# A change to a kernel

A Trainium2 kernel in Tile. Each change is traced through the code before it is run; then its result is given, and at the end why.

## The inputs

The reference program's inputs, by name, type and shape:

~~~text
x: float32 [8, 112, 256]
ctx_512: float32 [8, 375, 128]
L0_attn_Wih_q: float32 [1024, 256]
L0_attn_Whh_q: float32 [1024, 256]
L0_attn_b_q: float32 [1024]
L0_attn_Wih_k: float32 [1024, 256]
L0_attn_Whh_k: float32 [1024, 256]
L0_attn_b_k: float32 [1024]
L0_attn_Wq1: float32 [64, 256]
L0_attn_bq1: float32 [64]
L0_attn_Wq2: float32 [1024, 64]
L0_attn_bq2: float32 [1024]
L0_attn_Wk1: float32 [64, 256]
L0_attn_bk1: float32 [64]
L0_attn_Wk2: float32 [256, 64]
L0_attn_bk2: float32 [256]
L0_attn_Wv: float32 [256, 256]
L0_attn_bv: float32 [256]
L0_attn_Wo: float32 [256, 1024]
L0_xattn_Wq: float32 [256, 256]
L0_xattn_bq: float32 [256]
L0_xattn_Wk: float32 [128, 256]
L0_xattn_bk: float32 [256]
L0_xattn_Wv: float32 [128, 256]
L0_xattn_bv: float32 [256]
L0_ffn_w_gate: int32 [768, 256]
L0_ffn_w_up: int32 [768, 256]
L0_ffn_w_down: int32 [256, 768]
L1_attn_Wq: float32 [256, 256]
L1_attn_bq: float32 [256]
L1_attn_Wk: float32 [256, 256]
L1_attn_bk: float32 [256]
L1_attn_Wv: float32 [256, 256]
L1_attn_bv: float32 [256]
L1_attn_Wo: float32 [256, 256]
L1_attn_bo: float32 [256]
L1_xattn_Wq: float32 [256, 256]
L1_xattn_bq: float32 [256]
L1_xattn_Wk: float32 [128, 256]
L1_xattn_bk: float32 [256]
L1_xattn_Wv: float32 [128, 256]
L1_xattn_bv: float32 [256]
L1_xattn_Wo: float32 [256, 256]
L1_xattn_bo: float32 [256]
L1_ffn_gate_w: float32 [9, 256]
L1_ffn_dyn_gate_w: float32 [8, 128, 256]
L1_ffn_dyn_up_w: float32 [8, 128, 256]
L1_ffn_dyn_down_w: float32 [8, 256, 128]
L1_ffn_sh_gate_w: float32 [1, 512, 256]
L1_ffn_sh_up_w: float32 [1, 512, 256]
L1_ffn_sh_down_w: float32 [1, 256, 512]
L2_attn_Wq: float32 [256, 1024]
L2_attn_Wk: float32 [256, 512]
L2_attn_Wv: float32 [256, 512]
L2_attn_Wo: float32 [1024, 256]
L2_xattn_ln1_g: float32 [256]
L2_xattn_ln1_b: float32 [256]
L2_xattn_ln2_g: float32 [256]
L2_xattn_ln2_b: float32 [256]
L2_xattn_a1_wq: float32 [16, 256, 32]
L2_xattn_a1_wk: float32 [16, 256, 32]
L2_xattn_a1_wv: float32 [16, 256, 32]
L2_xattn_a1_li1_w: float32 [512, 256]
L2_xattn_a1_li1_b: float32 [256]
L2_xattn_a1_lnx_g: float32 [256]
L2_xattn_a1_lnx_b: float32 [256]
L2_xattn_a1_lny_g: float32 [256]
L2_xattn_a1_lny_b: float32 [256]
L2_xattn_a1_ln3_g: float32 [256]
L2_xattn_a1_ln3_b: float32 [256]
L2_xattn_a1_li2_w: float32 [256, 1024]
L2_xattn_a1_li2_b: float32 [1024]
L2_xattn_a1_li3_w: float32 [1024, 256]
L2_xattn_a1_li3_b: float32 [256]
L2_xattn_a2_wq: float32 [16, 256, 32]
L2_xattn_a2_wk: float32 [16, 128, 32]
L2_xattn_a2_wv: float32 [16, 128, 32]
L2_xattn_a2_li1_w: float32 [512, 256]
L2_xattn_a2_li1_b: float32 [256]
L2_xattn_a2_lnx_g: float32 [256]
L2_xattn_a2_lnx_b: float32 [256]
L2_xattn_a2_lny_g: float32 [128]
L2_xattn_a2_lny_b: float32 [128]
L2_xattn_a2_ln3_g: float32 [256]
L2_xattn_a2_ln3_b: float32 [256]
L2_xattn_a2_li2_w: float32 [256, 1024]
L2_xattn_a2_li2_b: float32 [1024]
L2_xattn_a2_li3_w: float32 [1024, 256]
L2_xattn_a2_li3_b: float32 [256]
L2_ffn_w1_w: float32 [1024, 256]
L2_ffn_w1_s: float32 [1024]
L2_ffn_w2_w: float32 [1024, 256]
L2_ffn_w2_s: float32 [1024]
L2_ffn_h1_w: float32 [1024, 1024]
L2_ffn_h1_s: float32 [1024]
L2_ffn_h2_w: float32 [1024, 1024]
L2_ffn_h2_s: float32 [1024]
L2_ffn_w3_w: float32 [256, 1024]
L2_ffn_w3_s: float32 [256]
L3_attn_Wp: float32 [256, 40]
L3_attn_bp: float32 [40]
L3_attn_Wv: float32 [256, 256]
L3_attn_Wo: float32 [256, 256]
L3_xattn_Wq: float32 [256, 256]
L3_xattn_Wkv: float32 [512, 128]
L3_xattn_Wo: float32 [256, 256]
L3_ffn_gate_w: float32 [1024, 256]
L3_ffn_up_w: float32 [1024, 256]
L3_ffn_down_w: float32 [256, 1024]
L3_ffn_s_in: float32 [1]
L3_ffn_s_in_down: float32 [1]
~~~

## The kernel

This version passes the check below. Parts that the changes do not touch are left out, as marked.

~~~python
from contextlib import ExitStack
import numpy as np
import concourse.bass as bass
import concourse.tile as tile
from concourse import bass_isa, mybir
from concourse._compat import with_exitstack
F32 = mybir.dt.float32
I32 = mybir.dt.int32
BF16 = mybir.dt.bfloat16
AF = mybir.ActivationFunctionType
ALU = mybir.AluOpType
AX = mybir.AxisListType
ET = mybir.EngineType
PSUM = bass.MemoryType.PSUM
P = 128
# ... lines 16 to 20 left out
COLS = 2048
# ... lines 22 to 52 left out
def _weights(inp):
# ... lines 54 to 111 left out
    for j in range(3):
        cols = slice(512 * j, 512 * j + 512)
        blobs.append([(f"l1f_gate{j}", _fm(gate[:, cols])), (f"l1f_up{j}", _fm(up[:, cols]))])
    for j in range(2):
        blobs.append([(f"l1f_down{j}", _fm(down[768 * j : 768 * j + 768]))])
# ... lines 117 to 156 left out
    for n in ("h1", "h2"):
        for j in range(4):
            blobs.append([(f"l2f_{n}_{j}", _fm(f(f"{n}_w")[256 * j : 256 * j + 256].T))])
    blobs.append([("l2f_w3", _fm(f("w3_w").T))])
    v2 = [(f"l2f_{n}_s", _col(f(f"{n}_s"))) for n in ("w1", "w2", "h1", "h2")]
    for pf in ("a1", "a2"):
        for n in ("lnx_g", "lnx_b", "lny_g", "lny_b", "ln3_g", "ln3_b", "li2_b"):
            v2.append((f"{pf}_{n}", _col(xa(f"{pf}_{n}"))))
# ... lines 165 to 180 left out
    raw = [_fm(f("gate_w")), _fm(f("up_w")), _fm(f("down_w"))]
# ... lines 182 to 186 left out
    return blobs, ints, raw, v0 + v1 + v2 + v3
# ... lines 188 to 220 left out
def _lay(parts, cols=None):
# ... lines 222 to 231 left out
def _pack(inp):
    blobs, ints, raw, vec = _weights(inp)
    laid = [_lay(b, COLS) for b in blobs]
    where = {n: (i, *w) for i, (_, ws, _) in enumerate(laid) for n, w in ws.items()}
    v, vw, _ = _lay(vec)
    c, cw, _ = _lay(_constants())
    arrays = {
# ... lines 239 to 243 left out
        "in_wq": np.stack(raw),
# ... lines 245 to 248 left out
class _Ring:
# ... lines 250 to 253 left out
    def load(self):
        while len(self.tiles) < min(len(self.used), self.dead + NBUF):
            i = len(self.tiles)
            t = self.pool.tile([P, COLS], F32, tag="w", name=f"w{i}")
            n = self.used[i]
            self.nc.sync.dma_start(t[:, :n], self.src[i, :, :n])
            self.tiles.append(t)
# ... lines 261 to 264 left out
        i, at, rows, cols = self.where[name]
# ... lines 266 to 268 left out
class _Kernel:
    def __init__(self, ctx, tc, args, plan):
        self.tc, self.nc, self.args = tc, tc.nc, args
# ... lines 272 to 279 left out
        nc.sync.dma_start(self.x[:S], args["in_x"].rearrange("b s d -> s b d"))
        nv, ncst = args["in_vec"].shape[1], args["in_const"].shape[1]
        self.cst = pool.tile([P, ncst], F32, tag="cst", name="cst")
        nc.sync.dma_start(self.cst, args["in_const"])
        self.vec = pool.tile([P, nv], F32, tag="vec", name="vec")
        nc.sync.dma_start(self.vec, args["in_vec"])
        self.w = _Ring(nc, ring, args["in_w"], where, used)
        self.ctxT = pool.tile([P, NB * CTX], F32, tag="ctxT", name="ctxT")
        nc.scalar.dma_start(self.ctxT, args["in_ctxT"])
# ... lines 289 to 292 left out
        at, rows, cols = self.cw[name]
# ... lines 294 to 297 left out
    def t(self, pool, shape, tag, dt=F32):
        self.n += 1
        return pool.tile(shape, dt, tag=tag, name=f"{tag}_{self.n}")
# ... lines 301 to 306 left out
    def mm(self, out, pairs):
        for i, (lhsT, rhs) in enumerate(pairs):
# ... lines 309 to 336 left out
    def transposed(self, src, ps, evac, halves=(0, 1), tag="tr"):
        for half in halves:
            for kc in range(2):
                evac(self.turned(src, ps, kc, half, tag), kc, half)
    def ln_T(self, ps, half=None, tag="tr"):
        for h in (0, 1) if half is None else (half,):
            bs = slice(h * HB, (h + 1) * HB)
            self.normalise(self.x[:, bs, :], self.xn[:, bs, :], n=HB)
            for kc in range(2):
                self.cp(self.xnT[:, kc, h * HT : (h + 1) * HT], self.turned(self.xn, ps, kc, h, tag))
    def turned(self, src, ps, kc, half, tag="tr"):
        tp = self.t(ps, [P, 512], tag)
        for j in range(HB):
            self.nc.tensor.transpose(
                tp[:, j * S : (j + 1) * S],
                src[:S, half * HB + j, kc * P : (kc + 1) * P],
                self.ident[:S, :S],
            )
        return tp[:, :HT]
# ... lines 356 to 358 left out
    def add_to_x(self, b, ps, row=None):
# ... lines 360 to 363 left out
    def softmax_rows(self, sc, work, heads, scale, mask=None):
# ... lines 365 to 371 left out
        nc.vector.tensor_reduce(mx, src, AX.X, ALU.max)
# ... lines 373 to 375 left out
    def heads_T(self, e, work, ps, heads, mask=None):
        nc = self.nc
        tp = self.t(ps, [P, 512], "tr")
# ... lines 379 to 387 left out
    def scores(self, ps, qk):
        sc = self.t(ps, [P, 512], "sc")
        for j, (q, k) in enumerate(qk):
# ... lines 391 to 405 left out
    def project(self, ps, b, o_T, wo):
        out = self.t(ps, [P, 512], "mm")[:S, :D]
        self.mm(out, [(o, wo[:, c, :]) for c, o in enumerate(o_T)])
        return out
    def self_psum(self, ctx):
        return ctx.enter_context(self.tc.tile_pool(name="ps_self", bufs=2, space=PSUM))
    def l0_attn(self):
        nc, tc, w = self.nc, self.tc, self.w
        with ExitStack() as outer:
# ... lines 415 to 417 left out
            with tc.tile_pool(name="ps_l0a", bufs=2, space=PSUM) as ps:
# ... lines 419 to 425 left out
                for b in range(NB):
                    pm = self.t(ps, [P, 512], "mm")[:S, :D]
                    self.mm(pm, [(x, wv[:, k, :]) for k, x in enumerate(self.tokens(b))])
# ... lines 429 to 450 left out
    def lstm(self, hs, xs, ps0):
# ... lines 452 to 457 left out
        with tc.tile_pool(name="ps_lstm", bufs=2, space=PSUM) as ps, tc.tile_pool(
            name="lstm", bufs=2
        ) as work, tc.tile_pool(name="lstm_c", bufs=1) as cpool:
            xw = self.t(cpool, [P, 2, S // 16, 1024], "xw")
            cell = [self.t(cpool, [P, 64], f"cell{l}") for l in range(2)]
            def inputs(m, l, half):
# ... lines 464 to 466 left out
                self.mm(pm, [(x, wih[l][:, k, cols]) for k, x in enumerate(steps)])
# ... lines 468 to 484 left out
            gs = [from_inputs(0, l) for l in range(2)]
            hT = [None, None]
            for t in range(S):
                for l in range(2):
                    g = gs[l]
# ... lines 490 to 500 left out
                    if t + 1 < S:
                        gs[l] = from_inputs(t + 1, l)
# ... lines 503 to 522 left out
    def l0_attend(self, hs, vv):
        nc, tc, w = self.nc, self.tc, self.w
        wo = w("l0a_wo", 8)
        with ExitStack() as ctx:
# ... lines 527 to 529 left out
            for half in range(2):
                bs = slice(half * HB, (half + 1) * HB)
                hid = []
                for l, name in ((0, "q"), (1, "k")):
# ... lines 534 to 541 left out
                    hid.append(h)
# ... lines 543 to 579 left out
    def l0_xattn(self):
        nc, tc, w = self.nc, self.tc, self.w
        with ExitStack() as ctx:
# ... lines 583 to 586 left out
            wq, wk, wv = w("l0x_wq", 2), w("l0x_wk"), w("l0x_wv")
            bv = w("l0x_bv")
            qT = self.t(acts, [P, 2, T], "qT")
            for half in range(2):
                cols = slice(half * HT, (half + 1) * HT)
                for c in range(2):
                    pm = self.t(ps, [P, 512], "mm")[:, :HT]
                    self.mm(pm, [(wq[:, k, c * P : (c + 1) * P], self.xnT[:, k, cols]) for k in range(2)])
                    nc.vector.tensor_scalar(qT[:, c, cols], pm, self.v("l0x_bq", c), None, ALU.add)
            for b in range(NB):
# ... lines 597 to 608 left out
                self.mm(sc, [(q, kT[:, c, :]) for c, q in enumerate(self.tokens(b, qT))])
                nm = self.t(self.small, [P, 1], "nm")[:S]
                nc.vector.tensor_reduce(nm, sc, AX.X, ALU.max, negate=True)
# ... lines 612 to 614 left out
                nc.vector.tensor_reduce(su, e, AX.X, ALU.add)
# ... lines 616 to 625 left out
        tp = self.t(ps, [P, 512], "tr")
# ... lines 627 to 633 left out
    def l0_ffn(self):
        nc, tc = self.nc, self.tc
        with ExitStack() as ctx:
# ... lines 637 to 640 left out
            for i in range(3):
                wi = self.t(wp, [P, 1536], f"wi{i}", I32)
                nc.gpsimd.dma_start(wi, self.args["in_wint"][i])
                wf = self.t(wp, [P, 1536], f"wf{i}")
                nc.vector.tensor_scalar(wf, wi, 1.0 / 127.0, None, ALU.mult)
                ws.append(wf)
# ... lines 647 to 657 left out
    def gate_up(self, ps, wg, wu, cols, half):
        gu = self.t(ps, [P, 2, 512], "gu")
        toks = slice(half * HT, (half + 1) * HT)
        for i, m in enumerate((wg, wu)):
            self.mm(gu[:, i, :HT], [(m[:, k, cols], self.xnT[:, k, toks]) for k in range(2)])
        return gu
    def ffn_out(self, ps, hT, wd, half):
        for j in range(HB):
            pm = self.t(ps, [P, 512], "mm")[:S, :D]
            self.mm(pm, [(hT[:, c, j * S : (j + 1) * S], m) for c, m in enumerate(wd)])
# ... lines 668 to 675 left out
    def shifts(self, sc, nm, at):
        for j in range(4):
            self.nc.vector.tensor_reduce(nm[:S, :, j, at], sc[j], AX.X, ALU.max, negate=True)
    def chunks_T(self, ps, src):
        tp = self.t(ps, [P, 512], "tr")
# ... lines 681 to 694 left out
    def l1_attn(self):
        nc, tc, w = self.nc, self.tc, self.w
        wq, wk, wv, wo = w("l1a_wq", 2), w("l1a_wk", 2), w("l1a_wv", 2), w("l1a_wo", 4)
        bv, bo = w("l1a_bv").rearrange("p (h d) -> p h d", h=16), w("l1a_bo")
        with ExitStack() as ctx:
# ... lines 700 to 711 left out
            def query_key(half, c, which):
                cols = slice(half * HT, (half + 1) * HT)
                out, m, name, scale = ((qT, wq, "q", 0.25), (kT, wk, "k", 1.0))[which]
# ... lines 715 to 717 left out
            def value(b):
                pm = self.t(ps, [P, 512], "mm")[:S, :D]
                self.mm(pm, [(x, wv[:, k, :]) for k, x in enumerate(self.tokens(b))])
# ... lines 721 to 732 left out
            def exponent(b):
# ... lines 734 to 737 left out
                for j in range(4):
                    eT = self.t(work, [P, 4, S], f"eT{j}")[:S]
                    nc.scalar.activation(eT, sT[j], AF.Exp)
                    eTs[b].append(eT)
# ... lines 742 to 792 left out
    def cross(self, name, cT, qsrc, wq, wk, wv, wo, hd, scale, finish, ctx, bq=None, bk=None, bv=None):
# ... lines 794 to 797 left out
        ps = ctx.enter_context(tc.tile_pool(name=f"ps_{name}", bufs=2, space=PSUM))
# ... lines 799 to 823 left out
        def query(half, c):
            cols = slice(half * HT, (half + 1) * HT)
            pm = self.t(ps1, [P, 512], "mm")[:, :HT]
            self.mm(pm, [(wq[:, k, c * P : (c + 1) * P], self.xnT[:, k, cols]) for k in range(2)])
# ... lines 828 to 832 left out
        def score(b, c):
            toks = slice(b * S, (b + 1) * S)
            es[b, c] = [self.t(ps4, [P, 512], "sc")[:S, :CTX] for _ in range(4)]
            for j, sc in enumerate(es[b, c]):
                r = slice(32 * j, 32 * j + hd)
                self.mm(sc, [(qT[r, c, toks], keys[b][r, c, :])])
        def exponent(b, c):
            if c == 0:
                sums[b] = self.t(self.small, [P, 16], "xsu")[:S]
            for j, sc in enumerate(es[b, c]):
                nm = self.t(self.small, [P, 1], f"xnm{j}")[:S]
                nc.vector.tensor_reduce(nm, sc, AX.X, ALU.max, negate=True)
# ... lines 845 to 904 left out
        with tc.manual_schedule(engines={ET.PE, ET.DVE, ET.Activation}):
            score(0, 0)
            exponent(0, 0)
            for n, (b, c) in enumerate(steps):
# ... lines 909 to 979 left out
    def route(self, ps, pool):
# ... lines 981 to 983 left out
        for b in range(NB):
            self.mm(pl[:, b, :], [(x, rt[:, k, :]) for k, x in enumerate(self.tokens(b))])
# ... lines 986 to 997 left out
        nc.vector.tensor_reduce(m, dyn, AX.X, ALU.max)
        tt(pr, dyn, bc(m), ALU.subtract)
        nc.scalar.activation(pr, pr, AF.Exp)
        nc.vector.tensor_reduce(su, pr, AX.X, ALU.add)
# ... lines 1002 to 1011 left out
        left, ab, rw = t3("left"), t3("ab"), t3("rw")
# ... lines 1013 to 1015 left out
        for r in range(4):
            top, sel, best, fac, num = t2("top"), t3("sel"), t2("best"), t3("fac"), t3("num")
            nc.vector.tensor_reduce(top, left, AX.X, ALU.max)
            tt(sel, left, bc(top), ALU.is_equal)
            tt(sel, sel, first, ALU.mult)
            nc.vector.tensor_reduce(best, sel, AX.X, ALU.max)
# ... lines 1022 to 1034 left out
            nc.vector.tensor_reduce(mu, ex, AX.X, ALU.add)
# ... lines 1036 to 1046 left out
        nc.vector.tensor_reduce(su, rw, AX.X, ALU.add)
        nc.vector.reciprocal(su, su)
        tt(rw, rw, bc(su), ALU.mult)
        mk, before = t3("mk", 9), t3("before")
# ... lines 1051 to 1065 left out
        nc.vector.tensor_reduce(m, ml, AX.X, ALU.max)
        tt(ml, ml, bc(m, 9), ALU.subtract)
        nc.scalar.activation(ml, ml, AF.Exp)
        nc.vector.tensor_reduce(su, ml, AX.X, ALU.add)
        nc.vector.reciprocal(su, su)
        tt(ml, ml, bc(su, 9), ALU.mult)
        nc.vector.tensor_reduce(su, ml[:, :, 0:8], AX.X, ALU.add)
# ... lines 1073 to 1075 left out
    def l2_attn(self):
        nc, tc, w = self.nc, self.tc, self.w
        wq, wk, wv, wo = w("l2a_wq", 2), w("l2a_wk", 2), w("l2a_wv", 2), w("l2a_wo", 8)
        scale = float(1.0 / np.sqrt(np.float32(128)))
        cos, sin = (self.c(n)[:, None, :].to_broadcast([P, HB, S]) for n in ("cos", "sin"))
        with ExitStack() as ctx:
# ... lines 1082 to 1085 left out
            for half in range(2):
# ... lines 1087 to 1089 left out
                for out, m, n in ((qT, wq, 8), (kT, wk, 4)):
# ... lines 1091 to 1103 left out
                for j in range(HB):
# ... lines 1105 to 1108 left out
                    self.mm(pm, [(x, wv[:, k, :]) for k, x in enumerate(self.tokens(b))])
                    self.cp(vb[:S], pm.rearrange("p (h d) -> p h d", h=4))
                    o = self.t(work, [P, 8, P], "o")
                    for g in range(2):
# ... lines 1113 to 1118 left out
                        for i, h in enumerate(hs):
# ... lines 1120 to 1126 left out
    def row_sums(self, e, heads):
        ri = self.t(self.small, [P, 4], "rsum")[:S, :heads]
        self.nc.vector.tensor_reduce(ri, e, AX.X, ALU.add)
# ... lines 1130 to 1168 left out
    def a1_attend(self, x1, xo):
        nc, tc, w = self.nc, self.tc, self.w
        wq, wk, wv, li1 = w("a1_wq", 2), w("a1_wk", 2), w("a1_wv", 2), w("a1_li1", 4)
        scale = float(32**-0.5)
        ones, gt = self.c("ones"), self.c("gt")
        with ExitStack() as ctx:
# ... lines 1175 to 1186 left out
            def query_key(half, c, which):
                cols = slice(half * HT, (half + 1) * HT)
                out, m, src = ((qT, wq, self.xnT), (kT, wk, ynT))[which]
# ... lines 1190 to 1193 left out
            def value(b):
                vbs[b] = self.t(work, [P, 16, 32], "vb")
                pm = self.t(ps1, [P, 512], "mm")[:S]
                self.mm(pm, [(y, wv[:, k, :]) for k, y in enumerate(self.tokens(b, ynT))])
# ... lines 1198 to 1206 left out
            def exponent(b):
# ... lines 1208 to 1220 left out
                for j in range(4):
# ... lines 1222 to 1225 left out
                    eTs[b].append(eT)
                    mTs[b].append(mT)
            def denominators(b):
                su = self.t(ps1, [P, 512], "su")[:, : 4 * S]
                for j, eT in enumerate(eTs.pop(b)):
# ... lines 1231 to 1250 left out
            with tc.manual_schedule(engines={ET.PE, ET.DVE, ET.Activation}):
                for b in range(NB):
                    score(b)
                    if b < 4:
                        query_key(1, b, 0)
                    if b > 0:
                        denominators(b - 1)
                    if b > 1:
                        result(b - 2)
                    shifted(b)
                    if b < 4:
                        query_key(1, b, 1)
                    exponent(b)
                    if b > 0:
                        attend(b - 1)
                    if b + 1 < NB:
                        value(b + 1)
                denominators(NB - 1)
                result(NB - 2)
                attend(NB - 1)
                result(NB - 1)
    def a2_attend(self, x1, xo):
        nc, tc, w = self.nc, self.tc, self.w
        li1 = w("a2_li1", 4)
        with ExitStack() as ctx:
            keep = ctx.enter_context(tc.tile_pool(name="a2", bufs=1))
            yT = self.t(keep, [P, NB * CTX], "yT")
            with tc.tile_pool(name="a2_c", bufs=1) as pool, tc.tile_pool(
                name="ps_a2c", bufs=2, space=PSUM
            ) as ps:
                cx = self.t(pool, [P, NB * NCH, DC], "cx")
                nc.gpsimd.dma_start(cx[:CH], self.args["in_ctx"].rearrange("(n p) d -> p n d", p=CH))
                self.normalise(cx, cx, CH, NB * NCH)
                for b in range(NB):
                    tp = self.t(ps, [P, 512], "tr")
                    for c in range(NCH):
                        nc.tensor.transpose(
                            tp[:, c * CH : (c + 1) * CH], cx[:CH, b * NCH + c, :], self.ident[:CH, :CH]
                        )
                    nc.vector.tensor_scalar(
                        yT[:, b * CTX : (b + 1) * CTX], tp[:, :CTX],
                        self.v("a2_lny_g"), self.v("a2_lny_b"), ALU.mult, ALU.add,
                    )
                self.normalise(x1, self.xn)
            self.cross(
                "a2", yT,
                lambda ps, half: self.transposed(self.xn, ps, self.affine_T(self.xnT, "a2", "lnx"), (half,)),
                w("a2_wq", 2), w("a2_wk"), w("a2_wv"), li1, 32, float(32**-0.5),
                lambda b, ps: self.attended(xo, x1, w("a2_li1_b"), b, ps), ctx,
            )
    def mha_mlp(self, pf, xo):
        nc, tc, w = self.nc, self.tc, self.w
        li2, li3, b3 = w(f"{pf}_li2", 2), w(f"{pf}_li3", 8), w(f"{pf}_li3_b")
        with ExitStack() as ctx:
            acts = ctx.enter_context(tc.tile_pool(name=f"{pf}_m", bufs=2))
            ps = ctx.enter_context(tc.tile_pool(name=f"ps_{pf}m", bufs=2, space=PSUM))
            self.normalise(xo, self.xn)
            self.transposed(self.xn, ps, self.affine_T(self.xnT, pf, "ln3"))
            for half in range(2):
                toks = slice(half * HT, (half + 1) * HT)
                hT = self.t(acts, [P, 8, HT], "hT")
                for c in range(8):
                    pm = self.t(ps, [P, 512], "mm")[:, :HT]
                    self.mm(pm, [(li2[:, k, c * P : (c + 1) * P], self.xnT[:, k, toks]) for k in range(2)])
                    nc.scalar.activation(hT[:, c, :], pm, AF.Gelu, bias=self.v(f"{pf}_li2_b", c))
                for j in range(HB):
                    b = half * HB + j
                    pm = self.t(ps, [P, 512], "mm2")[:S, :D]
                    self.mm(pm, [(hT[:, c, j * S : (j + 1) * S], li3[:, c, :]) for c in range(8)])
                    nc.gpsimd.tensor_tensor(xo[:S, b, :], xo[:S, b, :], b3[:S, :], ALU.add)
                    nc.vector.tensor_tensor(xo[:S, b, :], pm, xo[:S, b, :], ALU.add)
    def open_l3(self, ctx):
        pool = ctx.enter_context(self.tc.tile_pool(name="keep_l3", bufs=1))
        self.ident16 = self.t(pool, [P, P], "ident16", BF16)
        self.nc.vector.tensor_copy(self.ident16, self.ident)
        self.wq = [self.t(pool, [P, 2048], f"wq{i}", BF16) for i in range(3)]
        self.igs = self.t(pool, [P, 4], "igs")
    def l2_ffn(self):
        nc, tc, w = self.nc, self.tc, self.w
        with ExitStack() as ctx:
# ... lines 1331 to 1336 stand in the diff
            for half in range(2):
                toks = slice(half * HT, (half + 1) * HT)
                for c in range(8):
                    gu = self.gate_up(ps, w1, w2, slice(c * P, (c + 1) * P), half)
                    sg = self.t(work, [P, HT], "sg")
                    nc.scalar.activation(sg, gu[:, 0, :HT], AF.Silu, scale=self.v("l2f_w1_s", c))
                    nc.vector.scalar_tensor_tensor(
                        hT[:, c, toks], gu[:, 1, :HT], self.v("l2f_w2_s", c), sg, ALU.mult, ALU.mult
                    )
            w.done("l2f_w2")
            for n in ("h1", "h2"):
                src, hT = hT, self.t(acts, [P, 8, T], "hT")
                for j in range(4):
                    m = w(f"l2f_{n}_{j}", 8)
                    for i in range(2):
                        c = 2 * j + i
                        for half in range(2):
                            toks = slice(half * HT, (half + 1) * HT)
                            pm = self.t(ps, [P, 512], "mm")[:, :HT]
# ... lines 1356 to 1362 stand in the diff
                self.mm(pm, [(h, w3[:, c, :]) for c, h in enumerate(self.tokens(b, hT))])
# ... lines 1364 to 1370 stand in the diff
        wp, wv, wo = w("l3a_wp", 2), w("l3a_wv", 2), w("l3a_wo", 2)
        with ExitStack() as ctx:
            acts = ctx.enter_context(tc.tile_pool(name="l3a", bufs=1))
            work = ctx.enter_context(tc.tile_pool(name="l3a_w", bufs=2))
            ps1 = ctx.enter_context(tc.tile_pool(name="ps1_l3a", bufs=1, space=PSUM))
            ps2 = ctx.enter_context(tc.tile_pool(name="ps2_l3a", bufs=2, space=PSUM))
            self.normalise(self.x, self.xn)
            self.transposed(
                self.xn, ps1, lambda tp, kc, half: self.cp(self.xnT[:, kc, half * HT : (half + 1) * HT], tp)
            )
            pT = self.t(acts, [P, 2, T], "pT")
            pD = self.t(acts, [P, 2, 5, T], "pD")
            depth = self.c("depth")
            for c in range(2):
                for half in range(2):
                    toks = slice(half * HT, (half + 1) * HT)
                    pm = self.t(ps1, [P, 512], "mm")[:, :HT]
                    self.mm(pm, [(wp[:, k, c * P : (c + 1) * P], self.xnT[:, k, toks]) for k in range(2)])
                    nc.scalar.activation(pT[:, c, toks], pm, AF.Sigmoid, bias=self.v("l3a_bp", c))
                nc.vector.tensor_scalar(
                    pT[:, c, :], pT[:, c, :], self.c("p_sign"), self.c("p_off"), ALU.mult, ALU.add
                )
                for i in range(5):
                    nc.vector.tensor_scalar(pD[:, c, i, :], pT[:, c, :], depth[:, i : i + 1], None, ALU.mult)
            for b in range(NB):
                cols = slice(b * S, (b + 1) * S)
                vb = self.t(work, [P, 8, 33], "vb")
                nc.gpsimd.memset(vb[:S, :, 32:33], 1.0)
                pm = self.t(ps1, [P, 512], "mm")[:S, :D]
                self.mm(pm, [(x, wv[:, k, :]) for k, x in enumerate(self.tokens(b))])
                self.cp(vb[:S, :, :32], pm.rearrange("p (h d) -> p h d", h=8))
                o = self.t(work, [P, 2, 4, 32], "o")
                for rp in (0, 2):
                    e = self.t(work, [P, 4, S], "e")[:S]
                    for j in range(2):
                        r = slice(32 * (rp + j), 32 * (rp + j) + 10)
                        ag = self.t(ps2, [P, 3, 512], "ag")
                        agree = [
                            ag[:S, i // 2, (i % 2) * 2 * S : (i % 2 + 1) * 2 * S] for i in range(5)
                        ]
                        for i in range(4, -1, -1):
                            for c in range(2):
                                self.mm(agree[i][:, c * S : (c + 1) * S], [(pT[r, c, cols], pD[r, c, i, cols])])
                        ej = e[:, 2 * j : 2 * j + 2, :].rearrange("p h t -> p (h t)")
                        nc.scalar.copy(ej, agree[4])
                        for i in range(3, -1, -1):
                            nc.vector.scalar_tensor_tensor(ej, ej, 1.0, agree[i], ALU.add, ALU.mult)
                    nc.scalar.activation(e, e, AF.Exp, scale=0.2)
                    eT = self.heads_T(e, work, ps1, 4, self.c("le"))
                    av = self.t(ps1, [P, 512], "mm")[:S, :132].rearrange("p (r c d) -> p c r d", r=2, c=2)
                    for j in range(2):
                        for c in range(2):
                            self.mm(av[:, c, j, :], [(eT[:, 2 * j + c, :], vb[:S, c * 4 + rp + j, :])])
                    for c in range(2):
                        self.divided(o[:S, c, rp : rp + 2, :], av[:, c], 32)
                oT = self.out_T(o.rearrange("p c h d -> p (c h d)"), work, ps1, D)
                self.add_to_x(b, self.project(ps1, b, oT, wo))
    def l3_xattn(self):
        w = self.w
        with ExitStack() as ctx:
            self.cross(
                "l3x", self.ctxT, self.ln_T, w("l3x_wq", 2), w("l3x_wk"), w("l3x_wv"), w("l3x_wo", 4), 16, 0.25,
                self.add_to_x, ctx,
            )
        w.done("l3x_wo")
    def quantise(self, pool, src, dst, rows, n, gs, amax=None):
        nc = self.nc
        nb = n // 16
        def blocks(a):
            return a.rearrange("p (k e) -> p k e", e=16)
        def bc(a):
            return a[:, :, None].to_broadcast([rows, nb, 16])
        def sm(tag):
            return self.t(pool, [P, nb], f"q{tag}{nb}")[:rows]
        if amax is None:
            amax = sm("m")
            nc.vector.tensor_reduce(amax, blocks(src), AX.X, ALU.max, apply_absolute_value=True)
        sc, st, z = sm("s"), sm("t"), sm("z")
        nc.vector.tensor_scalar(sc, amax, 1.0 / 6.0, gs, ALU.mult, ALU.mult)
        nc.vector.tensor_scalar(sc, sc, 448.0, None, ALU.min)
        big = 1.5 * 2.0**23
        nc.vector.tensor_scalar(
            st.bitcast(I32), sc.bitcast(I32), 0x7F800000, None, ALU.bitwise_and
        )
        nc.vector.tensor_scalar(st, st, 0.125 * big, 2.0**-9 * big, ALU.mult, ALU.max)
        nc.vector.tensor_tensor(sc, sc, st, ALU.add)
        nc.vector.tensor_tensor(sc, sc, st, ALU.subtract)
        nc.vector.scalar_tensor_tensor(z, sc, 0.0, sc, ALU.is_equal, ALU.add)
        nc.vector.reciprocal(z, z)
        nc.vector.tensor_scalar(z, z, gs, 1.0 + 2.0**-23, ALU.mult, ALU.mult)
        a = self.t(pool, [P, n], f"qa{n}")[:rows]
        m = self.t(pool, [P, n], f"qm{n}")[:rows]
        nc.vector.tensor_tensor(blocks(a), blocks(src), bc(z), ALU.mult)
        nc.vector.tensor_scalar(a, a, 6.0, -6.0, ALU.min, ALU.max)
        nc.vector.tensor_scalar(m.bitcast(I32), a.bitcast(I32), 0x7F800000, None, ALU.bitwise_and)
        nc.vector.tensor_scalar(m, m, 1.0, 0.5 * big, ALU.max, ALU.mult)
        nc.vector.tensor_tensor(a, a, m, ALU.add)
        nc.vector.tensor_tensor(a, a, m, ALU.subtract)
# ... lines 1469 to 1480 stand in the diff
            nc.gpsimd.partition_all_reduce(gs, top, P, bass_isa.ReduceOp.max)
# ... lines 1482 to 1498 stand in the diff
        d = self.wq[2].rearrange("p (k n) -> p k n", k=8)
        with ExitStack() as ctx:
            acts = ctx.enter_context(tc.tile_pool(name="l3f", bufs=1))
            pool = ctx.enter_context(tc.tile_pool(name="l3f_x", bufs=1))
            work = ctx.enter_context(tc.tile_pool(name="l3f_h", bufs=2))
            ps = ctx.enter_context(tc.tile_pool(name="ps_l3f", bufs=2, space=PSUM))
            s_in, s_down = self.v("l3f_s_in"), self.v("l3f_s_in_down")
            sc = self.t(acts, [P, 3], "sc")
            inv = self.t(acts, [P, 2], "inv")
            nc.vector.reciprocal(inv[:, 0:1], s_in)
            nc.vector.reciprocal(inv[:, 1:2], s_down)
            for i, j in enumerate((0, 0, 1)):
                nc.vector.tensor_tensor(sc[:, i : i + 1], self.igs[:, i : i + 1], inv[:, j : j + 1], ALU.mult)
            self.normalise(self.x, self.xn)
            xq = self.t(acts, [P, NB, D], "xq", BF16)
            xqT = self.t(acts, [P, 2, T], "xqT", BF16)
            for half in range(2):
                bs = slice(half * HB, (half + 1) * HB)
                flat = [a[:S, bs, :].rearrange("p b d -> p (b d)") for a in (self.xn, xq)]
                self.quantise(pool, *flat, S, HB * D, s_in[:S])
                tp = self.t(ps, [P, 2, HT], "tr16", BF16)
                for kc in range(2):
                    for j in range(HB):
                        nc.tensor.transpose(
                            tp[:, kc, j * S : (j + 1) * S],
                            xq[:S, half * HB + j, kc * P : (kc + 1) * P],
                            self.ident16[:S, :S],
                        )
                nc.scalar.copy(xqT[:, :, half * HT : (half + 1) * HT], tp)
            for b0 in range(0, NB, 2):
                hid = self.t(work, [P, 2, 1024], "hid")[:S]
                for j in range(2):
                    xb = self.tokens(b0 + j, xqT)
                    for i in range(2):
                        gu = self.t(ps, [P, 2, 512], "gu")
                        cols = slice(i * 512, (i + 1) * 512)
                        for n, m in enumerate((g, u)):
                            self.mm(gu[:S, n, :], [(x, m[:, k, cols]) for k, x in enumerate(xb)])
                        sg = self.t(work, [P, 512], "sg")[:S]
                        nc.scalar.activation(sg, gu[:S, 0, :], AF.Silu, scale=sc[:S, 0:1])
                        nc.vector.scalar_tensor_tensor(
                            hid[:, j, cols], gu[:S, 1, :], sc[:S, 1:2], sg, ALU.mult, ALU.mult
                        )
                hq = self.t(work, [P, 2, 1024], "hq", BF16)[:S]
                flat = [a.rearrange("p b d -> p (b d)") for a in (hid, hq)]
                self.quantise(pool, *flat, S, 2048, s_down[:S])
                for j in range(2):
                    tp = self.t(ps, [P, 8, S], "tr16", BF16)
                    for c in range(8):
                        nc.tensor.transpose(
                            tp[:, c, :], hq[:, j, c * P : (c + 1) * P], self.ident16[:S, :S]
                        )
                    hT = self.t(work, [P, 8, S], "hqT", BF16)
                    nc.scalar.copy(hT, tp)
                    y = self.t(ps, [P, 512], "y")[:S, :D]
                    self.mm(y, [(hT[:, c, :], d[:, c, :]) for c in range(8)])
                    x = self.x[:S, b0 + j, :]
                    nc.vector.scalar_tensor_tensor(x, y, sc[:S, 2:3], x, ALU.mult, ALU.add)
    def store(self, out):
        self.nc.sync.dma_start(out.rearrange("b s d -> s b d"), self.x[:S])
SUBLAYERS = [
    "l0_attn", "l0_xattn", "l0_ffn", "l1_attn", "l1_xattn", "l1_ffn",
    "l2_attn", "l2_xattn", "l2_ffn", "l3_attn", "l3_xattn", "l3_ffn",
]
@with_exitstack
def decoder(ctx: ExitStack, tc: tile.TileContext, args, out, plan, sublayers=SUBLAYERS):
    k = _Kernel(ctx, tc, args, plan)
    for name in sublayers:
        if name == "l2_ffn":
            k.open_l3(ctx)
        getattr(k, name)()
    k.store(out)
def kernel(**inputs):
    import concourse.bacc as _bacc
    from concourse.bass_utils import run_bass_kernel_spmd as _run
    arrays, plan = _pack({n: np.asarray(a) for n, a in inputs.items()})
    nc = _bacc.Bacc("TRN2", target_bir_lowering=False, num_devices=1)
    args = {
        n: nc.dram_tensor(n, a.shape, mybir.dt.from_np(a.dtype), kind="ExternalInput").ap()
        for n, a in arrays.items()
    }
    out = nc.dram_tensor("out_x", (NB, S, D), F32, kind="ExternalOutput").ap()
    with tile.TileContext(nc) as tc:
        decoder(tc, args, out, plan)
    r = _run(nc, [arrays], core_ids=[0])
    return r.results[0]["out_x"]
~~~

## The check

Each version is built for the chip and then run in the instruction-level simulator with its race detector on. The run must end, and the outputs must be finite and agree with the reference within bounds. A version can fail by a data race, a semaphore race, a deadlock, NaN or inf, wrong values, a read of memory that it has not written, or a refusal by the build. The simulator fills memory that was never written with NaN and refuses most reads of bytes that still belong to an earlier tile. Tile gives a tile its slot at its first write; tiles of one tag take their slots in the order in which the code first writes them, while other ready work may be reordered; a deadlock over slots is found when the kernel is built. The race detector takes semaphore waits and drains, with what follows from them, as order. Queue order serves between TensorE's matmuls and transposes, except in the row-tile case below; on another engine it does not order a compute instruction's write after an earlier compute instruction's read, whatever the distance. It also counts as data races, when nothing orders them, two engines on one PSUM bank and 32-partition quadrant, reads included; two matmuls from different row tiles of one tiling mode into one bank and quadrant; and two Pool instructions in which different Q7 cores both read or both write the same 16 partitions, the cores being counted from each operand's start partition. A wait on an engine's compute instruction covers its earlier compute instructions. Most reads of SBUF or PSUM bytes last written under another tensor's name are refused, padding included.

## Change 1, to the kernel above

~~~diff
--- before.py
+++ after.py
@@ -1331,6 +1331,9 @@
             acts = ctx.enter_context(tc.tile_pool(name="l2f", bufs=2))
             work = ctx.enter_context(tc.tile_pool(name="l2f_w", bufs=2))
             ps = ctx.enter_context(tc.tile_pool(name="ps_l2f", bufs=2, space=PSUM))
+            quant = ctx.enter_context(tc.tile_pool(name="l3w", bufs=1))
+            l3 = iter(self.l3_weights(quant, ps))
+            next(l3)
             self.ln_T(ps)
             w1, w2 = w("l2f_w1", 2), w("l2f_w2", 2)
             hT = self.t(acts, [P, 8, T], "hT")
@@ -1356,7 +1359,7 @@
                             self.mm(pm, [(m[:, k, i * P : (i + 1) * P], src[:, k, toks]) for k in range(8)])
                             nc.scalar.activation(hT[:, c, toks], pm, AF.Gelu, scale=self.v(f"l2f_{n}_s", c))
                     w.done(f"l2f_{n}_{j}")
-            quant = ctx.enter_context(tc.tile_pool(name="l3w", bufs=1))
+                    next(l3, None)
             w3, s3 = w("l2f_w3", 8), w("l2f_w3_s")
             for b in range(NB):
                 pm = self.t(ps, [P, 512], "mm")[:S, :D]
@@ -1364,7 +1367,6 @@
                 y = self.t(work, [P, D], "y")[:S]
                 nc.vector.tensor_tensor(y, pm, s3[:S, :], ALU.mult)
                 nc.vector.tensor_tensor(self.x[:S, b, :], self.x[:S, b, :], y, ALU.add)
-            self.l3_weights(quant, ps)
         w.done("l2f_w3")
     def l3_attn(self):
         nc, tc, w = self.nc, self.tc, self.w
@@ -1469,12 +1471,14 @@
         nc.vector.tensor_tensor(blocks(dst), blocks(a), bc(sc), ALU.mult)
     def l3_weights(self, pool, ps):
         nc = self.nc
-        for i, (nk, no) in enumerate(((2, 8), (2, 8), (8, 2))):
-            raw = self.t(pool, [P, COLS], "raw")
-            nc.gpsimd.dma_start(raw, self.args["in_wq"][i])
+        raws, wqs = {}, {}
+        def loaded(i):
+            raws[i] = self.t(pool, [P, COLS], "raw")
+            nc.gpsimd.dma_start(raws[i], self.args["in_wq"][i])
+        def rounded(i, nk, no):
             amax = self.t(pool, [P, P], "amax")
             nc.vector.tensor_reduce(
-                amax, raw.rearrange("p (k e) -> p k e", e=16), AX.X, ALU.max, apply_absolute_value=True
+                amax, raws[i].rearrange("p (k e) -> p k e", e=16), AX.X, ALU.max, apply_absolute_value=True
             )
             top, gs = (self.t(pool, [P, 1], n) for n in ("top", "gs"))
             nc.vector.tensor_reduce(top, amax, AX.X, ALU.max)
@@ -1482,17 +1486,29 @@
             nc.vector.reciprocal(gs, gs)
             nc.vector.tensor_scalar(gs, gs, 448.0 * 6.0, None, ALU.mult)
             nc.vector.reciprocal(self.igs[:, i : i + 1], gs)
-            wq = self.t(pool, [P, no, nk * P], "wq", BF16)
-            flat = wq.rearrange("p o k -> p (o k)")
+            wqs[i] = self.t(pool, [P, no, nk * P], "wq", BF16)
+            flat = wqs[i].rearrange("p o k -> p (o k)")
             for h in range(2):
                 cols = slice(h * 1024, (h + 1) * 1024)
-                self.quantise(pool, raw[:, cols], flat[:, cols], P, 1024, gs, amax[:, h * 64 : (h + 1) * 64])
+                self.quantise(pool, raws[i][:, cols], flat[:, cols], P, 1024, gs, amax[:, h * 64 : (h + 1) * 64])
+        def turned(i, nk, no):
             out = self.wq[i].rearrange("p (k n) -> p k n", k=nk)
             for k in range(nk):
                 tp = self.t(ps, [P, 1024], "tr", BF16)
                 for o in range(no):
-                    nc.tensor.transpose(tp[:, o * P : (o + 1) * P], wq[:, o, k * P : (k + 1) * P], self.ident16)
+                    nc.tensor.transpose(tp[:, o * P : (o + 1) * P], wqs[i][:, o, k * P : (k + 1) * P], self.ident16)
                 nc.vector.tensor_copy(out[:, k, :], tp[:, : no * P])
+        sizes = ((2, 8), (2, 8), (8, 2))
+        loaded(0)
+        yield
+        for i in range(4):
+            if i > 0:
+                turned(i - 1, *sizes[i - 1])
+            if i < 3:
+                rounded(i, *sizes[i])
+            if i < 2:
+                loaded(i + 1)
+            yield
     def l3_ffn(self):
         nc, tc = self.nc, self.tc
         g, u = (m.rearrange("p (k n) -> p k n", k=2) for m in self.wq[:2])
~~~

### Trace

1. The hunks in order.
- Hunk 1 (l2_ffn head): opens pool `l3w` (bufs=1) before `ln_T`, builds the generator `l3`, and takes its first step.
- Hunk 2: drops the later opening of `l3w` and adds `next(l3, None)` after each `w.done(f"l2f_{n}_{j}")`.
- Hunk 3: drops `self.l3_weights(quant, ps)` after the output loop.
- Hunk 4: splits the weight loop into `loaded` (tag `raw`, DMA from `in_wq`) and the first half of `rounded` (tags `amax`, `top`, `gs`).
- Hunk 5: the rest of `rounded` (tag `wq`, the quantise tags), `turned` (PSUM tag `tr`, destination `self.wq[i]`), and the driver loop with its yields.

2. Does the generator run to its end? `next(l3)` executes `loaded(0)` and stops at the first yield. The eight `next(l3, None)` calls come from n in (h1, h2) and j in 0..3.
- h1 j=0: i=0, `rounded(0)`, `loaded(1)`.
- h1 j=1: i=1, `turned(0)`, `rounded(1)`, `loaded(2)`.
- h1 j=2: i=2, `turned(1)`, `rounded(2)`; `i < 2` is false, so nothing loads.
- h1 j=3: i=3, `turned(2)`; `i < 3` is false.
- h2 j=0: the generator returns and the default `None` absorbs the StopIteration. h2 j=1..3 yield None again.

All three weights are traced, each exactly once, before the `l2f_w3` loop. The three-weight total equals the old loop's.

3. Python scope: can a name be unbound? `raws` and `wqs` are assigned before the closures and only mutated by key. `rounded` receives `nk, no`, and its `i` is its own parameter. `turned` is a local function, and nothing inside `l3_weights` meant `self.turned`. The left-in line `nc.gpsimd.partition_all_reduce(gs, top, P, ...)` sits at the indent of `rounded`'s body, between the `top` reduction and `nc.vector.reciprocal(gs, gs)`. The names resolve.

4. Tag `raw`, one slot. raw0 is written by the DMA in `loaded(0)`. Its readers are the `amax` reduce and, in both quantise calls, `tensor_tensor(blocks(a), blocks(src), bc(z))`. `loaded(1)` is traced after both halves, so raw1's first write waits on raw0's release and no later-traced reader of raw0 exists. `rounded(1)` reads `raws[1]`, and `loaded(2)` follows it. `rounded(2)` reads `raws[2]`. A circle would need a raw0 reader behind raw1's write, and step 2's order has none.

5. Tag `wq`, also one slot, with its reader moved into a later step. wq0 is written in `rounded(0)` and read in `turned(0)`, which opens the i=1 step. wq1's first write is in `rounded(1)`, after it. Had `rounded(i)` come before `turned(i-1)`, slot order would bite. The lines `if i > 0: turned(...)` then `if i < 3: rounded(...)` put the transposes first. For the last weight, `turned(2)` runs alone at i=3.

6. Other single-slot tags: `amax`, `top`, `gs`, and the quantise tiles of 64 and 1024 columns. Each lives inside one `rounded` call; `gs` is last read by the second quantise, and `igs[:, i:i+1]` is taken before. Nothing from these is used in `turned`, so none of these tiles is held across a yield.

7. PSUM space and tag sharing. Pool `ps_l2f` has bufs=2: `gu` [P,2,512] F32 is 4 KiB, two banks, times 2 = 4 banks; `mm` 2 banks; `tr` 2 banks. That is 8 banks. `tr` is asked as [P,512] F32 (2048 bytes) by `ln_T` and [P,1024] BF16 (2048 bytes) by `turned`, so the maximum stays one bank. `ln_T`'s four `tr` tiles are traced and evacuated before `turned(0)`'s first one. The count holds at 8.

8. Do the interleaved transposes harm an open accumulation? At h1 j=1 the `self.mm(pm, ...)` groups of eight matmuls use `mm` banks, while `turned(0)` writes `tr` banks. The Trainium skill's PSUM page says a 1- or 2-byte transpose clears the has-written bits of its own bank and overwrites. Two live tiles never share a bank, so an `mm` group keeps its bits even if the scheduler places transposes between its matmuls. The transposes fill 128 two-byte columns from byte offsets o*256: even runs on 4-byte starts, hence each element lands at its own address.

9. Are all the bytes read from `tp` written? For i=0 and 1: nk=2, no=8, eight transposes fill 1024 columns and the copy reads `no * P` = 1024. For i=2: nk=8, no=2, 256 columns are written and 256 read. The output `self.wq[2]` viewed as k=8 has 256 columns per k. Shapes agree, and no stale `ln_T` bytes in the slot are read.

10. Bank conflicts: `nc.vector.tensor_copy(out[:, k, :], tp...)` reads `tr` while PE may write the other `tr` slot, a different bank. ScalarE's Gelu reads `mm`. A same-slot rewrite waits on the tile's release. No two engines meet in one bank.

11. First reads of moved inputs. `self.ident16`, `self.wq` and `self.igs` are created in `open_l3`, which `decoder` calls before `l2_ffn`; `ident16` is written there by `tensor_copy`. `in_wq` is an input array. Their consumers in `l3_ffn` are traced long after, under the same names.

12. SBUF space. Both versions have `l2f`, `l2f_w` and `l3w` open together by the end of `l2_ffn`. `l3w` holds raw 8192, amax 512, wq 4096, qa 4096, qm 4096 and three small tiles of 256 bytes, about 21 KiB. The joint peak was already required. New is only its overlap with `ln_T`, the gate loop and the h1/h2 loops. Whether `normalise` opens a temporary pool is in left-out lines; no printed line shows one, and calls such as `l3_ffn`'s run with several pools open.

13. Pool queue. `raw` DMAs and `partition_all_reduce` now come earlier. The DMA of raw1 waits on VectorE reads of raw0, whose own Pool need, all-reduce 0, is traced ahead of it. all-reduce 1 needs raw1, which is ahead of it. The queue has no backward dependence. Pool operands `gs` and `top` are SBUF tiles over all 128 partitions from start 0; the VectorE-to-Pool-to-VectorE chain goes by tracked tiles, so it gets waits. Any Pool work hidden in `normalise` touches other tiles.

14. Weight ring. `_Ring.load` runs on the sync queue with its own tag `w`; `next(l3, None)` after `w.done` neither fetches nor retires a ring tile. The ring's sequence is unaltered.

15. Weighing: no certain fault appears. The riskiest new access is `turned(i - 1)` reading the one-slot `wq` a step later, closed by its place ahead of `rounded(i)`. Next is the prefetch of `raw` into its single slot, closed by `loaded(i + 1)` coming after `rounded(i)`. The residual risk is the left-out `normalise` and its space. The expectation is that the version passes with the same arithmetic as before.

Verdict before the run: it passes the check (chance of passing: 92 in 100).

### Result

The version passed the check.

## Why change 1 passed

A near version was refused by the build:

~~~text
ValueError: Not enough space for pool "l3w" with 41.3125 kb per partition, max_allocated=0 in MemoryType.SB. There was 22.875 kb per partition left
  Pool allocated at kernel.py:1334
  line 1595, in kernel: decoder(tc, args, out, plan)
~~~

From that version to this one:

~~~diff
--- before.py
+++ after.py
@@ -1472,9 +1472,8 @@
     def l3_weights(self, pool, ps):
         nc = self.nc
-        raws, wqs = [], {}
-        for i in range(3):
-            raws.append(self.t(pool, [P, COLS], f"raw{i}"))
+        raws, wqs = {}, {}
+        def loaded(i):
+            raws[i] = self.t(pool, [P, COLS], "raw")
             nc.gpsimd.dma_start(raws[i], self.args["in_wq"][i])
-        yield
         def rounded(i, nk, no):
             amax = self.t(pool, [P, P], "amax")
@@ -1488,5 +1487,5 @@
             nc.vector.tensor_scalar(gs, gs, 448.0 * 6.0, None, ALU.mult)
             nc.vector.reciprocal(self.igs[:, i : i + 1], gs)
-            wqs[i] = self.t(pool, [P, no, nk * P], f"wq{i % 2}", BF16)
+            wqs[i] = self.t(pool, [P, no, nk * P], "wq", BF16)
             flat = wqs[i].rearrange("p o k -> p (o k)")
             for h in range(2):
@@ -1501,9 +1500,13 @@
                 nc.vector.tensor_copy(out[:, k, :], tp[:, : no * P])
         sizes = ((2, 8), (2, 8), (8, 2))
+        loaded(0)
+        yield
         for i in range(4):
+            if i > 0:
+                turned(i - 1, *sizes[i - 1])
             if i < 3:
                 rounded(i, *sizes[i])
-            if i > 0:
-                turned(i - 1, *sizes[i - 1])
+            if i < 2:
+                loaded(i + 1)
             yield
     def l3_ffn(self):
~~~

The change could most easily have broken on the single-slot tags of `l3w`, in space and in order.

Space: `raw` 8192, `wq`, `qa` and `qm` 4096 each, `amax` 512, three 256-byte tiles and `top` and `gs` at 32 bytes each after padding give 21824 bytes, 21.3125 KiB. The near version's `f"raw{i}"` adds two tiles of 8 KiB and `f"wq{i % 2}"` one of 4 KiB: 41.3125 KiB, exactly the message's figure. The pool opens at the same place in both, so 22.875 KiB were left and this version fits with 1.5625 KiB spare. The rule, that every tag takes its own slots while equal tags share them, comes from Tile; the limit comes from the message.

Order: with one `wq` slot, wq1's first write must wait for wq0's transposes. `turned(i - 1, *sizes[i - 1])` stands ahead of `rounded(i, *sizes[i])`, and `loaded(i + 1)` comes after the last read of `raws[i]`. The near version had `rounded` first, which its two `wq` tags allowed. That order on one slot was not run. wq0's transposes need nothing from wq1 and Tile may move ready work ahead, so the slot rule alone shows a wait there and no circle.

On a chip. No chip run of this version is shown, and a pass in the simulator leaves that open.

The trace in hindsight. The forecast was right. Steps 4 and 5 decide the order, and step 12 the space.

Step 5's aside that "slot order would bite" with `rounded(i)` first is not shown by any run, and nothing printed makes that order a deadlock.

Step 12's "about 21 KiB" leaves out `top` and `gs`; its listed tiles make 21760 bytes and the padded pair brings 21824. It argued fit from "The joint peak was already required", which the old opening of `l3w` inside the same `ExitStack` supports, but it never had the free space to compare with. The message supplies that, and the margin is thin. Steps 12 and 13 rested partly on the left-out `normalise`; the pass settles the space doubt and shows no race there in the simulator.

To carry over. When a one-shot helper is split into interleaved steps over a bufs=1 pool, trace each tag's last read against the next tile's first write, and add the pool up in bytes, since a separate tag per tile buys freedom of order with space.
